# A change to a kernel

A Trainium2 kernel in raw Bass. Each change is traced through the code before it is run; then its result is given, and at the end why.

## The inputs

From the reference program:

~~~python
kernel_name = 'mk_flamingo_gated_d4_seqx_r4_97f1f4'
~~~

The reference program's inputs, by name, type and shape:

~~~text
x: float32 [2, 1024, 256]
ctx_1024: float32 [2, 77, 256]
mask_Bx1x1xS2_fk0: float32 [2, 1, 1, 77]
mask_BxS2_bf1: bool [2, 77]
mask_BxS2_bk0: bool [2, 77]
g_xattn: float32 [4]
g_ffn: float32 [4]
L0_xattn_Wq: float32 [256, 256]
L0_xattn_bq: float32 [256]
L0_xattn_Wk: float32 [256, 256]
L0_xattn_bk: float32 [256]
L0_xattn_Wv: float32 [256, 256]
L0_xattn_bv: float32 [256]
L0_xattn_Wo: float32 [256, 256]
L0_xattn_bo: float32 [256]
L0_ffn_routing_token: float32 [256]
L0_ffn_light_gamma: float32 [256]
L0_ffn_light_w1: float32 [256, 128]
L0_ffn_light_b1: float32 [128]
L0_ffn_light_w2: float32 [128, 256]
L0_ffn_light_b2: float32 [256]
L0_ffn_heavy_gamma: float32 [256]
L0_ffn_heavy_w1: float32 [256, 1024]
L0_ffn_heavy_b1: float32 [1024]
L0_ffn_heavy_w2: float32 [1024, 256]
L0_ffn_heavy_b2: float32 [256]
L1_xattn_g_x: float32 [256]
L1_xattn_b_x: float32 [256]
L1_xattn_g_l: float32 [256]
L1_xattn_b_l: float32 [256]
L1_xattn_Wq: float32 [256, 1024]
L1_xattn_Wkv: float32 [256, 2048]
L1_xattn_Wout: float32 [1024, 256]
L1_xattn_g_o: float32 [256]
L1_xattn_b_o: float32 [256]
L1_ffn_w1: float32 [1024, 256]
L1_ffn_conv_w: float32 [1024, 1, 3]
L1_ffn_conv_b: float32 [1024]
L1_ffn_w2: float32 [256, 1024]
L2_xattn_Wq: float32 [256, 256]
L2_xattn_bq: float32 [256]
L2_xattn_Wk: float32 [256, 256]
L2_xattn_bk: float32 [256]
L2_xattn_Wv: float32 [256, 256]
L2_xattn_bv: float32 [256]
L2_xattn_Wo: float32 [256, 256]
L2_xattn_bo: float32 [256]
L2_ffn_wg: float32 [8, 256]
L2_ffn_bg: float32 [8]
L2_ffn_Wgate: float32 [8, 1024, 256]
L2_ffn_Wup: float32 [8, 1024, 256]
L2_ffn_Wdown: float32 [8, 256, 1024]
L3_xattn_ln_x_g: float32 [256]
L3_xattn_ln_x_b: float32 [256]
L3_xattn_ln_l_g: float32 [256]
L3_xattn_ln_l_b: float32 [256]
L3_xattn_q_gamma: float32 [64]
L3_xattn_k_gamma: float32 [64]
L3_xattn_W_q: float32 [256, 256]
L3_xattn_W_kv: float32 [256, 512]
L3_xattn_W_out: float32 [256, 256]
L3_xattn_b_out: float32 [256]
L3_ffn_ln1_w: float32 [256]
L3_ffn_ln1_b: float32 [256]
L3_ffn_w_qkv: float32 [256, 768]
L3_ffn_w_proj: float32 [256, 256]
L3_ffn_ln2_w: float32 [256]
L3_ffn_ln2_b: float32 [256]
L3_ffn_gate_w: float32 [256, 8]
L3_ffn_gate_b: float32 [8]
L3_ffn_w1: float32 [8, 256, 1024]
L3_ffn_w2: float32 [8, 1024, 256]
~~~

## The kernel

This version passes the check below. Parts that the changes do not touch are left out, as marked.

~~~python
from collections import deque
from contextlib import ExitStack
import concourse.bass as bass
from concourse import mybir
import numpy as np
P = 128
B, S, D = 2, 1024, 256
TOK = B * S
KD = D // P
NT = S // P
TT = TOK // P
CH = 512
NC = TOK // CH
CT = CH // P
SC = 77
F32 = mybir.dt.float32
BF16 = mybir.dt.bfloat16
U32 = mybir.dt.uint32
U8 = mybir.dt.uint8
ALU = mybir.AluOpType
ACT = mybir.ActivationFunctionType
AX = mybir.AxisListType
EPS = 1e-5
# ... lines 24 to 29 stand in the diff
        self.base = turn * per_pass if per_pass else 0
    def add(self, ins):
        self.n += 1
        ins.then_inc(self.sem, 1)
    def wait(self, passed=None):
        if passed is None:
            self.eng.wait_ge(self.sem, self.base + self.n)
        else:
            pause(self.eng, self.sem, self.base + self.n, passed)
    def close(self):
        assert self.n == self.per_pass, f"{self.n} steps, {self.per_pass} declared"
def pause(eng, sem, value, passed):
    eng.wait_ge(sem, value)
    eng.sem_inc(passed, 1)
def tiles_of(dram, first, n):
    return dram[bass.ds(first, n * P), :].rearrange("(t p) d -> p t d", p=P)
def row_tile(dram, parts):
    return dram.partition_broadcast(parts)
class Consts:
    def __init__(self, nc):
        self.nc, self.taken = nc, []
    def semaphore(self, name):
        self.taken.append(self.nc.alloc_semaphore(name))
# ... lines 53 to 55 left out
        self.nc.all_engine_barrier()
        self.taken = []
def slot_units(top):
# ... lines 59 to 65 stand in the diff
    c = Consts(nc)
    def sb(name, shape, dt=F32):
        return ctx.enter_context(nc.sbuf_tensor(name, shape, dt))
# ... lines 69 to 75 stand in the diff
    c.x = sb("x", [P, TT, D])
# ... lines 77 to 97 stand in the diff
            step.wait()
            step.add(pool.memset(c.half64[0:64, 0:64], 1.0))
            step.add(pool.memset(c.half64[64:128, 64:128], 1.0))
# ... lines 101 to 107 left out
        def _(act):
            act.wait_ge(gates_loaded, 32)
            nc.scalar.activation(c.gates[:], c.gates[:], ACT.Tanh).then_inc(gates_done, 1)
# ... lines 111 to 113 left out
def norm_stats(nc, dve, step, x, stats, mv, n, parts=P):
# ... lines 115 to 119 left out
def norm_apply(nc, dve, step, out, x, mv, rstd, std, n, parts=P):
# ... lines 121 to 126 left out
def plan_cross(units):
# ... lines 128 to 200 left out
    events += [("value", units - 1), ("sums", units - 1)]
    ends = [(rings[i][0], rings[i][1], TT - CT + i) for i in range(3)] + [(0, None, TT - 1)]
    events += [("early", *e) for e in ends]
# ... lines 204 to 210 stand in the diff
    plan = plan_cross(U)
    act_jobs = [(e[3], *e[4:]) for e in plan if e[0] == "job"]
# ... lines 213 to 215 left out
    with ExitStack() as ctx:
        def sb(n, shape, dt=F32):
            return ctx.enter_context(nc.sbuf_tensor(f"{name}_{n}", shape, dt))
        slots = ctx.enter_context(nc.psum_tensor(f"{name}_slots", [P, 4, 512], F32))
        ring = ctx.enter_context(nc.psum_tensor(f"{name}_ring", [P, 3, 512], F32))
# ... lines 221 to 224 left out
        x, xn, xT = c.x, sb("xn", [P, 2, CT, D]), sb("xT", [P, KD, TOK])
        stats, mv = sb("stats", [P, CT, 6]), sb("mv", [P, NC, CT, 2])
        size, lean, power = sb("size", [P, NC, CT]), sb("lean", [P, NC, CT]), sb("power", [P, CT])
# ... lines 228 to 234 left out
        W = sb("W", [P, 4, 4, P])
        probs = sb("probs", [P, PROBS, 2, 2 * CH])
        raw = [sb(f"raw{i}", [P, CH]) for i in range(2)]
        turned, inv, rsum = sb("turned", [P, CH]), sb("inv", [P, CH // 32]), sb("rsum", [P, CH])
# ... lines 239 to 252 left out
        def _(sp):
            def load_x(n):
                sp.dma_start(x[:, n * CT:(n + 1) * CT, :], tiles_of(x_in, n * CH, CT)).then_inc(x_loaded[n], 16)
            if x_in is not None:
                load_x(0)
            sp.dma_start(cT[:], ctx_t.rearrange("(k p) n -> p k n", p=P)).then_inc(s["c_loaded"], 16)
            sp.dma_start(wk[:], w["k"]).then_inc(s["k_loaded"], 16)
            if mask is not None:
                sp.dma_start(mask_in[:], mask.rearrange("b n -> (b n)").unsqueeze(0)).then_inc(s["mask_loaded"], 16)
# ... lines 262 to 264 left out
            sp.dma_start(bv[:], w["bv"].unsqueeze(0)).then_inc(s["v_loaded"], 16)
# ... lines 266 to 272 left out
        def _(pool):
            step = Tally(pool, s["pool_step"])
            pool.memset(ones_row[:], 1.0).then_inc(s["rows_set"], 1)
            if mask is not None:
                pool.memset(mask_rows[:], 0.0).then_inc(s["rows_set"], 1)
                pool.wait_ge(s["rows_set"], 2)
                pool.memset(mask_rows[:].rearrange("p (j d) -> p j d", d=32)[:, :, 17:20], 1.0).then_inc(s["rows_set"], 1)
# ... lines 280 to 288 stand in the diff
                step.add(pool.tensor_scalar(size[:, n, :], var, EPS, None, ALU.add))
                step.wait()
                step.add(pool.tensor_tensor(size[:, n, :], size[:, n, :], power[:], ALU.pow))
                step.wait()
                step.add(pool.tensor_tensor(lean[:, n, :], mean, size[:, n, :], ALU.mult))
                step.wait()
                pool.tensor_scalar(lean[:, n, :], lean[:, n, :], -1.0, None, ALU.mult).then_inc(s["size_ready"], 1)
# ... lines 296 to 301 left out
            def scale(u):
# ... lines 303 to 317 left out
        def _(pe):
# ... lines 319 to 349 left out
            def maxima(banks, u, step):
# ... lines 351 to 355 left out
                for t in range(4):
                    for e in range(2):
                        j = 2 * step + e
                        rows = slice(32 * j, 32 * j + 32)
# ... lines 360 to 367 left out
            def scores(u):
# ... lines 369 to 375 left out
                for j in range(4):
                    rows = slice(32 * j, 32 * j + 32)
# ... lines 378 to 552 left out
def plan_self(units, steps):
# ... lines 554 to 595 left out
    order = [2 * s + h for h in range(2) for s in range(steps // 2)]
# ... lines 597 to 655 left out
def self16(nc, c, name, w, ln):
# ... lines 657 to 667 left out
    with ExitStack() as ctx:
        def sb(n, shape, dt=F32):
            return ctx.enter_context(nc.sbuf_tensor(f"{name}_{n}", shape, dt))
        slots = ctx.enter_context(nc.psum_tensor(f"{name}_slots", [P, 4, 512], F32))
        ring = ctx.enter_context(nc.psum_tensor(f"{name}_ring", [P, 3, 512], F32))
# ... lines 673 to 676 left out
        x, xn, xT = c.x, sb("xn", [P, 2, CT, D]), sb("xT", [P, KD, TOK])
        stats, mv = sb("stats", [P, CT, 6]), sb("mv", [P, NC, CT, 2])
        size, lean, size1, lean1 = sb("size", [P, NC, CT]), sb("lean", [P, NC, CT]), sb("size1", [P, NC, CT]), sb("lean1", [P, NC, CT])
# ... lines 680 to 687 left out
        W = sb("W", [P, 2, 4, P])
        probs = sb("probs", [P, PROBS, 2, S])
        raw = [sb(f"raw{i}", [P, CH]) for i in range(2)]
        turned, inv, rsum = sb("turned", [P, CH]), sb("inv", [P, CH // 32]), sb("rsum", [P, CH])
# ... lines 692 to 711 left out
        def _(pool):
# ... lines 713 to 767 left out
            def scale(u):
# ... lines 769 to 783 left out
        def _(pe):
# ... lines 785 to 808 left out
            def maxima(banks, u, k):
# ... lines 810 to 812 left out
                for e in range(2):
                    j = 2 * (k // 2 % 2) + e
                    rows = slice(32 * j, 32 * j + 32)
# ... lines 816 to 822 left out
            def scores(n, u, i):
# ... lines 824 to 831 left out
                for j in range(4):
                    rows = slice(32 * j, 32 * j + 32)
# ... lines 834 to 1006 left out
def plan64(pairs, rms):
# ... lines 1008 to 1011 left out
    events, slot, ring, n_max, n_turn = [], 0, 0, 0, 0
# ... lines 1013 to 1019 left out
        for at, k, after in waiting[:n]:
# ... lines 1021 to 1028 left out
        for at in ready[:n]:
# ... lines 1030 to 1046 left out
    for kind in ("q", "k", "c") + (("qs", "ks", "cs") if rms else ()):
# ... lines 1048 to 1063 left out
    for at in range(phases):
# ... lines 1065 to 1129 left out
def cross64(nc, c, name, w_qkv, w_o, gate, ctx_in, mask, mask_t, ln, rms=None, out_ln=None, out_b=None, x_copy=None):
# ... lines 1131 to 1134 left out
    HALF = S // 2
# ... lines 1136 to 1147 left out
    with ExitStack() as ctx:
        def sb(n, shape, dt=F32):
            return ctx.enter_context(nc.sbuf_tensor(f"{name}_{n}", shape, dt))
        x, lT = c.x, sb("lT", [P, KD, TOK])
        slots = ctx.enter_context(nc.psum_tensor(f"{name}_slots", [P, 4, 512], F32))
        ring = ctx.enter_context(nc.psum_tensor(f"{name}_ring", [P, RING, 512], F32))
# ... lines 1154 to 1157 left out
        xn = sb("xn", [P, 2, CT, D])
        stats, mv = sb("stats", [P, CT, 6]), sb("mv", [P, NC, CT, 2])
        size, lean = sb("size", [P, NC, CT]), sb("lean", [P, NC, CT])
# ... lines 1161 to 1171 left out
        tops, top = sb("tops", [P, 2 * NT, 3]), sb("top", [P, 2 * NT])
        W = sb("W", [P, 2 * NT, 64], BF16)
# ... lines 1174 to 1176 left out
        turned, inv = sb("turned", [P, HALF]), sb("inv", [P, HALF // 32])
# ... lines 1178 to 1579 left out
        def _(dve):
# ... lines 1581 to 1647 left out
            def turn(n, at, lo, hi, used):
                tiles = [a.rearrange("p (e t) k -> p e t k", e=2)[:, :, lo:hi, :] for a in (tops[:], W[:])]
# ... lines 1650 to 1689 left out
            def close(n, m):
                chunk, part = x[:, n * CT:(n + 1) * CT, :], acc[:, n * CT:(n + 1) * CT, :]
# ... lines 1692 to 1777 left out
def ffn0(nc, c, name, gate, io):
    DH = io["l0_w1h"].shape[1]
    MH = DH // P
# ... lines 1781 to 1784 left out
    ROUNDS, CENTRES, SPAN = (21, 21, 7), (52.0, 52.0, 0.0), 27.0
    TINY = 1e-24 * EPS / D
    plan = plan0(MH, ROUNDS)
    LAST = sum(ROUNDS)
    with ExitStack() as ctx:
        def sb(n, shape, dt=F32):
            return ctx.enter_context(nc.sbuf_tensor(f"{name}_{n}", shape, dt))
        x, xn, xT = c.x, sb("xn", [P, TT, D]), sb("xT", [P, KD, TOK])
        stats, mv = sb("stats", [P, CT, 6]), sb("mv", [P, NC, CT, 2])
        size, lean, ratio = sb("size", [P, NC, CT]), sb("lean", [P, NC, CT]), sb("ratio", [P, NC, CT])
        floor, down, up = sb("floor", [P, NC, CT]), sb("down", [P, CT]), sb("up", [P, CT])
# ... lines 1796 to 1804 left out
        top, lift, least, part = sb("top", [P, B]), sb("lift", [P, B]), sb("least", [P, B, NT]), sb("part", [P, B])
        total, half, total_ln, na = sb("total", [P, B]), sb("half", [P, B]), sb("total_ln", [P, B]), sb("na", [P, B])
# ... lines 1807 to 1811 left out
        rows = ctx.enter_context(nc.psum_tensor(f"{name}_rows", [P, 4, 512], F32))
# ... lines 1813 to 1976 left out
        def _(act):
# ... lines 1978 to 1993 left out
            def light(n):
# ... lines 1995 to 1997 left out
                nc.scalar.activation(yl[n % 2][:].rearrange("p t d -> p (t d)"), out[:].rearrange("p t d -> p (t d)"), ACT.Copy,
                                     scale=gate_col).then_inc(s["light_kept"], 1)
            def heavy(n):
                act.wait_ge(s["heavy_psum"], n + 1)
                nc.scalar.activation(yh[:, n * CT:(n + 1) * CT, :].rearrange("p t d -> p (t d)"), out[:].rearrange("p t d -> p (t d)"), ACT.Copy,
                                     scale=gate_col).then_inc(s["heavy_kept"], 1)
# ... lines 2004 to 2032 left out
        def _(dve):
# ... lines 2034 to 2044 left out
            def dot(n):
# ... lines 2046 to 2055 left out
                cols = slice(n % 2 * CT, (n % 2 + 1) * CT)
# ... lines 2057 to 2108 left out
            def rank(b):
                tiles = slice(b * NT, (b + 1) * NT)
# ... lines 2111 to 2187 left out
def ffn1(nc, c, name, gate, io):
    DH = io["l1_w1"].shape[1]
    MH = DH // P
# ... lines 2191 to 2193 left out
    whole = [g < MH // 2 or g >= MH and g % 2 == 0 for g in range(G)]
    def tapped(g):
        return 2 * whole[:g].count(False)
    with ExitStack() as ctx:
        def sb(n, shape, dt=F32):
            return ctx.enter_context(nc.sbuf_tensor(f"{name}_{n}", shape, dt))
        x, xn, xq = c.x, sb("xn", [P, 2, CT, D]), sb("xq", [P, KD, TOK], BF16)
        stats, mv, power = sb("stats", [P, CT, 6]), sb("mv", [P, NC, CT, 2]), sb("power", [P, CT])
        size, lean = sb("size", [P, NC, CT]), sb("lean", [P, NC, CT])
        top, scale, step_size = sb("top", [P, CT]), sb("scale", [P, CT]), sb("step_size", [P, TT])
        w = [sb("w1", [P, KD * DH]), sb("w2", [P, MH * D])]
        wt = [sb("w1t", [P, KD, DH], BF16), sb("w2t", [P, MH, D], BF16)]
        part, mean, unit = sb("part", [P, 2]), sb("mean", [P, 2]), sb("unit", [P, 2])
# ... lines 2207 to 2214 left out
        def ps(n, shape):
            return ctx.enter_context(nc.psum_tensor(f"{name}_{n}", shape, F32))
        up, mixed, rows, misc = [ps(n, [P, 2, 512]) for n in ("up", "mixed", "rows", "misc")]
# ... lines 2218 to 2261 left out
        def _(pe):
            def total(i):
# ... lines 2264 to 2370 left out
        def _(act):
# ... lines 2372 to 2394 left out
            def silu(g, half):
# ... lines 2396 to 2402 left out
                nc.scalar.activation(act_out[g % KEEP][:, half * CH:(half + 1) * CH], mixed[:, half, :], ACT.Silu, bias=conv[:, g % MH, 3:4]).then_inc(s["silu_done"], 1)
# ... lines 2404 to 2409 left out
            def floor(b, m):
                a, n = act_out[(b * MH + m) % KEEP], b * MH + m
                act.wait_ge(s["shifted"], n + 1)
                nc.scalar.activation(a[:], a[:], ACT.Relu, bias=whole_part[:, 1:2]).then_inc(s["floored"], 1)
                act.wait_ge(s["floored"], n + 1)
                nc.scalar.activation(hq[:, b, m, :], a[:], ACT.Identity, bias=whole_part[:, 2:3]).then_inc(s["hq_ready"], 1)
# ... lines 2416 to 2431 left out
        def _(dve):
# ... lines 2433 to 2443 left out
            def quantise(n):
                chunk, cols = xn[:, n % 2, :, :], slice(n * CT, (n + 1) * CT)
# ... lines 2446 to 2460 left out
            def add_weights(i):
                dve.wait_ge(s["w2_loaded" if i else "w1_loaded"], 16)
                nc.vector.tensor_reduce(part[:, i:i + 1], w[i][:], AX.X, ALU.add, apply_absolute_value=True).then_inc(s["part_ready"], 1)
            def ternary(i):
                dve.wait_ge(s["total_psum"], i + 1)
                nc.vector.tensor_scalar(mean[:, i:i + 1], rows[:, i, 0:1], 1.0 / (D * DH), 1e-5, ALU.mult, ALU.max).then_inc(s["mean_ready"], 1)
# ... lines 2467 to 2551 left out
def moe(nc, c, name, x_out, gate, top, io, w, ln=None, base=None):
    E = EXPERTS
    DH = w["gate"].shape[1] // KD
    MH = DH // P
    ST = SLOTS // P
    tiles, UNITS = slot_tiles(top), slot_units(top)
    TILES, LAST = len(tiles), UNITS - 1
    assert tiles[0] == (0, 2) and tiles[-1] == (LAST, 1)
    up = "up" in w
# ... lines 2561 to 2573 stand in the diff
        tile_no, part_no = sb("tile_no", [P, TILES, 2]), sb("part_no", [P, 1])
        lg, rank = sb("lg", [P, TT, E]), sb("rank", [P, TT, E])
        cmp_ = sb("cmp", [P, E, NT, E])
        sel, slot, wt = sb("sel", [P, TT, E]), sb("slot", [P, TT, E]), sb("wt", [P, TT, E])
        lead, total = sb("lead", [P, TT]), sb("total", [P, TT])
        rows_of_e, count = sb("rows_of_e", [P, E]), sb("count", [P, 2, E])
        ends = [sb(f"ends{i}", [P, 2, E // 2 + E]) for i in range(2)]
        beyond, to_single = sb("beyond", [P, TT, E]), sb("to_single", [P, E])
        run = [sb(f"run{i}", [P, NT + TT, E]) for i in range(2)]
        passed_e = sb("passed_e", [P, TILES, 2, E - 1])
        expert = sb("expert", [P, TILES])
        expert_row = sb("expert_row", [P, TILES], U32)
        at, at_row = sb("at", [P, top, TT]), sb("at_row", [P, top, TT], U32)
# ... lines 2587 to 2598 stand in the diff
        if ln is not None:
            lnw = sb("lnw", [P, KD, 2])
# ... lines 2601 to 2617 stand in the diff
        block = ctx.enter_context(nc.Block())
        @block.sync
        def _(sp):
            for dst, src in consts:
                sp.dma_start(dst[:], src).then_inc(s["r_loaded"], 16)
            if base is not None:
                sp.wait_ge(c.base_stored, 16 * NC)
                sp.dma_start(base_sb[:], tiles_of(base, 0, TT)).then_inc(s["base_loaded"], 16)
# ... lines 2626 to 2645 stand in the diff
                    sp.dma_start(tiles_of(x_out, n * CH, CT), x[:, n * CT:(n + 1) * CT, :]).then_inc(s["stored"], 16)
                sp.wait_ge(s["stored"], 16 * NC)
        @block.gpsimd
        def _(pool):
            def fetch_hid(v):
                for n in weight_names[:-1]:
                    pool.indirect_dma_start(wb[v % 2][n][:], None, w[n],
                                            bass.IndirectOffsetOnAxis(expert_row[:, v:v + 1], 0)).then_inc(s[f"hid_w_loaded{v % 2}"], 16)
            def fetch_down(v):
                pool.indirect_dma_start(wb[v % 2]["down"][:], None, w["down"],
                                        bass.IndirectOffsetOnAxis(expert_row[:, v:v + 1], 0)).then_inc(s[f"down_w_loaded{v % 2}"], 16)
            pool.memset(zero_w[:], 0.0).then_inc(s["zeros_set"], 1)
            pool.memset(zero_x[:], 0.0).then_inc(s["zeros_set"], 1)
            for i in range(2):
                pool.memset(run[i][:, 0:NT, :], 0.0).then_inc(s["edges_set"], 1)
                pool.memset(ends[i][:, :, 0:E // 2], 0.0).then_inc(s["edges_set"], 1)
# ... lines 2662 to 2664 left out
            for n in range(NC):
                pool.wait_ge(s["var_ready"], n + 1)
                pool_step.add(pool.tensor_scalar(size[:, n, :], mv[:, n, :, 1], EPS, None, ALU.add))
                pool_step.wait()
                pool_step.add(pool.tensor_tensor(size[:, n, :], size[:, n, :], power[:], ALU.pow))
                pool_step.wait()
# ... lines 2671 to 2705 stand in the diff
                pe.wait_ge(s["xn_act"], n + 1)
                pe.wait_ge(s["xn_dve"], n + 1)
                if n >= 2:
                    pe.wait_ge(s["xT_ready"], n - 1)
                for k in range(KD):
                    for t in range(CT):
                        at_col = (2 * (n % 2) + k) * CH + t * P
                        last = nc.tensor.transpose(flat_hid[:, at_col:at_col + P], xn[:, n * CT + t, k * P:(k + 1) * P], c.ident[:])
                last.then_inc(s["chunk_turned"], 1)
            def logits(n):
                if n == 0:
                    pe.wait_ge(s["r_loaded"], n_cst)
# ... lines 2718 to 2720 left out
                for t in range(CT):
                    for k in range(KD):
                        last = nc.tensor.matmul(lg_ps[n][:, t * E:(t + 1) * E], xT[:, k, (n * CT + t) * P:(n * CT + t + 1) * P], wr[:, k, :],
                                                start=k == 0, stop=k == KD - 1)
# ... lines 2725 to 2736 stand in the diff
            pe.wait_ge(s["sel_ready"], 2)
# ... lines 2738 to 2746 stand in the diff
                last.then_inc(s["turned"], 1)
            def hidden(v):
                i, cols = v % 2, tiles[v][1] * P
                pe.wait_ge(s["xgt_ready"], v * KD + KD)
                pe.wait_ge(s[f"hid_w_loaded{i}"], 16 * (n_w - 1) * (v // 2 + 1))
                for m in range(MH):
# ... lines 2753 to 2758 left out
                    last.then_inc(s["hid_ready"], 1)
            def down(v, t):
                i = v % 2
                if t == 0:
                    pe.wait_ge(s[f"down_w_loaded{i}"], 16 * (v // 2 + 1))
                    pe.wait_ge(s["y_ready"], v + 1)
                for k in range(MH):
                    if t == 0:
                        pe.wait_ge(s["h_ready"], v * MH + HID + k + 1)
                    last = nc.tensor.matmul(out_ps[i][:, t, :], hh[:, k, t * P:(t + 1) * P], wb[i]["down"][:, k * D:(k + 1) * D],
# ... lines 2769 to 2785 stand in the diff
                    down(v, 1)
        @block.scalar
        def _(act):
# ... lines 2789 to 2795 stand in the diff
                    act.wait_ge(s["r_loaded"], n_cst)
                act.wait_ge(s["chunk_turned"], n + 1)
                for k in range(KD):
                    to, at_col = xT[:, k, n * CH:(n + 1) * CH], (2 * (n % 2) + k) * CH
                    if ln is None:
                        ins = nc.scalar.activation(to, flat_hid[:, at_col:at_col + CH], ACT.Copy)
                    else:
                        ins = nc.scalar.activation(to, flat_hid[:, at_col:at_col + CH], ACT.Identity, scale=lnw[:, k, 0:1], bias=lnw[:, k, 1:2])
# ... lines 2804 to 2809 left out
            if top > 1:
                act.wait_ge(s["shift_ready"], 2)
                nc.scalar.activation(wt[:], wt[:], ACT.Exp).then_inc(s["ex_ready"], 1)
            def spread(v):
                to, cols = xgT[v % 2], tiles[v][1] * P
                act.wait_ge(s["turned"], v + 1)
# ... lines 2816 to 2822 left out
            for v in range(TILES):
                cols = tiles[v][1] * P
                for m in range(MH):
                    act.wait_ge(s["hid_ready"], v * MH + m + 1)
                    if up:
                        if m >= 2:
                            act.wait_ge(s["h_ready"], v * MH + HID + m - 1)
                        nc.scalar.activation(sg[:, m % 2, 0:cols], hid[:, m % HID, 0, 0:cols], ACT.Silu).then_inc(s["silu_done"], 1)
                    else:
                        nc.scalar.activation(hh[:, m, 0:cols], hid[:, m % HID, 0, 0:cols], ACT.Gelu_apprx_tanh).then_inc(s["h_ready"], 1)
                if v + 1 < TILES:
                    spread(v + 1)
        @block.vector
        def _(dve):
# ... lines 2837 to 2844 stand in the diff
                for t in range(CT):
                    step.add(nc.vector.bn_stats(stats[:, t, :], x[:, n * CT + t, :]))
                step.wait()
                for t in range(CT):
                    ins = nc.vector.bn_aggr(mv[:, n, t, :], stats[:, t, :])
                ins.then_inc(s["var_ready"], 1)
# ... lines 2851 to 2857 stand in the diff
                    dve.wait_ge(s["r_loaded"], n_cst)
                dve.wait_ge(s["lg_psum"], n + 1)
                nc.vector.tensor_tensor(lg[:, n * CT:(n + 1) * CT, :], lg_ps[n][:, 0:CT * E].rearrange("p (t e) -> p t e", e=E),
                                        br[:].unsqueeze(1).broadcast_to([P, CT, E]), ALU.add).then_inc(s["lg_ready"], 1)
            def choose(h):
                part = slice(h * NT, (h + 1) * NT)
                here = lg[:, part, :]
# ... lines 2865 to 2875 left out
                nc.vector.tensor_scalar(sel[:, part, :], rank[:, part, :], top - 0.5, None, ALU.is_lt).then_inc(s["sel_ready"], 1)
                if top > 1:
                    nc.vector.tensor_tensor(wt[:, part, :], here, lead[:, part].unsqueeze(2).broadcast_to([P, NT, E]), ALU.subtract).then_inc(s["shift_ready"], 1)
# ... lines 2879 to 2936 left out
            step.add(nc.vector.scalar_tensor_tensor(beyond[:], beyond[:], 0.0, to_single[:].unsqueeze(1).broadcast_to([P, TT, E]), ALU.is_ge, ALU.mult))
            step.wait()
            nc.vector.tensor_copy(expert_row[:], expert[:]).then_inc(s["rows_ready"], 1)
            step.add(nc.vector.tensor_tensor(slot[:], slot[:], beyond[:], ALU.add))
            step.wait()
            step.add(nc.vector.tensor_tensor(rank[:], rank[:], slot[:], ALU.add))
            step.wait()
# ... lines 2944 to 2949 stand in the diff
                step.wait()
# ... lines 2951 to 2974 stand in the diff
                    for m in range(MH):
# ... lines 2976 to 2990 stand in the diff
                        ins = nc.vector.scalar_tensor_tensor(x[:, t, :], yg[:, t, j, :], scale, x[:, t, :], ALU.mult, ALU.add)
                        if j < top - 1 or t < (n + 1) * CT - 1:
                            step.add(ins)
                    if j == top - 1:
                        ins.then_inc(s["out_ready"], 1)
def pack64(wq, wk, wv, wo):
    pairs = wq.shape[1] // P
# ... lines 2998 to 3000 left out
def pack16(wq, bq, wk, bk, wv, bv, wo, bo):
# ... lines 3002 to 3006 left out
    bias = [padded((zero if v is None else v).reshape(1, D)).reshape(16, 32) for v in (bq, bk)]
# ... lines 3008 to 3013 left out
    packed = {"q": by_partition(padded(wq)), "k": by_partition(padded(wk)), "v": by_partition(wv), "o": by_partition(out.reshape(2 * D, D)),
              "bqk": np.concatenate([b.reshape(4, P).T for b in bias], 1)}
    if bv is not None:
        row = padded(bv.reshape(1, D)).reshape(16, 32)
        row[:, 16] = 1.0
        packed["v"], packed["bv"] = by_partition(padded(wv)), row.reshape(2 * D)
    return packed
def pack_experts(w):
# ... lines 3022 to 3029 stand in the diff
def by_partition(w):
    return w.reshape(-1, P, w.shape[1]).transpose(1, 0, 2)
def kernel(**inputs):
    import concourse.bacc as _bacc
    from concourse.bass_utils import run_bass_kernel_spmd as _run
    a = {k: np.ascontiguousarray(v) for k, v in inputs.items()}
    arrays = lay_out(a)
    nc = _bacc.Bacc("TRN2", target_bir_lowering=False, num_devices=1)
    io = {}
    feed = {}
    for n, v in arrays.items():
        v = np.ascontiguousarray(v)
        feed[f"in_{n}"] = v
        io[n] = nc.dram_tensor(f"in_{n}", v.shape, mybir.dt.from_np(v.dtype), kind="ExternalInput").ap()
    io["out"] = nc.dram_tensor("out_0", (TOK, D), F32, kind="ExternalOutput").ap()
    io["x6"] = nc.dram_tensor("x_6", (TOK, D), F32, kind="Internal").ap()
    program(nc, io)
    r = _run(nc, [feed], core_ids=[0])
    return r.results[0]["out_0"].reshape(B, S, D)
def weights(io, name):
    return {k[len(name) + 1:]: v for k, v in io.items() if k.startswith(name + "_")}
def program(nc, io):
# ... lines 3052 to 3058 stand in the diff
        cross64(nc, c, "l1x", io["l1_qkv"], io["l1_wo"], 1, io["ctx"], io["mask1"], io["mask1_t"], io["l1_ln"],
                    out_ln=(io["l1_go"], io["l1_bo"]))
# ... lines 3061 to 3063 left out
        cross16(nc, c, "l2x", None, weights(io, "l2x"), 2, io["ctx_t"])
# ... lines 3065 to 3074 left out
def lay_out(a):
    arrays = {"x": a["x"].reshape(TOK, D), "ctx": a["ctx_1024"].reshape(B * SC, D), "ctx_t": a["ctx_1024"].reshape(B * SC, D).T,
# ... lines 3077 to 3122 left out
~~~

## The check

Each version is built for the chip and then run in the instruction-level simulator with its race detector on. The run must end, and the outputs must be finite and agree with the reference within bounds. A version can fail by a data race, a semaphore race, a deadlock, NaN or inf, wrong values, a read of memory that it has not written, or a refusal by the build. The simulator fills memory that was never written with NaN and refuses most reads of bytes that still belong to an earlier tile. The race detector takes semaphore waits and drains, with what follows from them, as order. Queue order serves between TensorE's matmuls and transposes, except in the row-tile case below; on another engine it does not order a compute instruction's write after an earlier compute instruction's read, whatever the distance. It also counts as data races, when nothing orders them, two engines on one PSUM bank and 32-partition quadrant, reads included; two matmuls from different row tiles of one tiling mode into one bank and quadrant; and two Pool instructions in which different Q7 cores both read or both write the same 16 partitions, the cores being counted from each operand's start partition. A wait on an engine's compute instruction covers its earlier compute instructions. Most reads of SBUF or PSUM bytes last written under another tensor's name are refused, padding included.

## Change 1, to the kernel above

~~~diff
--- before.py
+++ after.py
@@ -24,6 +24,7 @@
 EXPERTS = 8
 SLOTS = 256
 ROUND = 1.5 * 2.0 ** 23
+ROW = D + 16
 class Tally:
     def __init__(self, eng, sem, per_pass=0, turn=0):
         self.eng, self.sem, self.per_pass, self.n = eng, sem, per_pass, 0
@@ -59,7 +60,14 @@
     return (TOK * top + EXPERTS * (P - 1)) // P
 def slot_tiles(top):
     pairs = (slot_units(top) - EXPERTS + 1) // 2
-    return [(2 * j, 2) for j in range(pairs)] + [(2 * pairs + k, 1) for k in range(EXPERTS - 1)]
+    order, singles = [(2 * j, 2) for j in range(pairs)], [(2 * pairs + k, 1) for k in range(EXPERTS - 1)]
+    tiles = [order[0], singles.pop(0)] if top > 1 else [order[0]]
+    each = (pairs - 1) // len(singles)
+    first = pairs - each * len(singles)
+    tiles += order[1:first]
+    for k, single in enumerate(singles):
+        tiles += order[first + k * each:first + (k + 1) * each] + [single]
+    return tiles
 class Kept:
     pass
 def setup(nc, ctx, io):
@@ -69,7 +77,7 @@
     c.ident = sb("ident", [P, P])
     c.ones = sb("ones", [P, P])
     c.earlier = sb("earlier", [P, P])
-    c.zeros = sb("zeros", [P, D])
+    c.empty = sb("empty", [P, ROW])
     c.eps = sb("eps", [P, 1])
     c.gates = sb("gates", [P, 8])
     c.half64 = sb("half64", [P, P])
@@ -77,21 +85,23 @@
     gates_loaded = c.semaphore("gates_loaded")
     consts_step = c.semaphore("consts_step")
     gates_done = c.semaphore("gates_done")
-    c.cleared = nc.alloc_semaphore("cleared")
+    c.cleared, c.spare_loaded = nc.alloc_semaphore("cleared"), nc.alloc_semaphore("spare_loaded")
     c.base_stored = nc.alloc_semaphore("base_stored")
-    io["slots_in"] = nc.dram_tensor("slots_in", (slot_units(2) * P, D), F32, kind="Internal").ap()
-    io["slots_out"] = nc.dram_tensor("slots_out", (slot_units(2) * P, D), F32, kind="Internal").ap()
+    for top in (1, 2):
+        io[f"slots_in{top}"] = nc.dram_tensor(f"slots_in{top}", (slot_units(top) * P, ROW), F32, kind="Internal").ap()
+    io["rows_out"] = nc.dram_tensor("rows_out", (2 * TOK + P, D), F32, kind="Internal").ap()
     with nc.Block() as block:
         @block.sync
         def _(sp):
             sp.dma_start(c.gates[:, 0:4], row_tile(io["g_xattn"], P)).then_inc(gates_loaded, 16)
             sp.dma_start(c.gates[:, 4:8], row_tile(io["g_ffn"], P)).then_inc(gates_loaded, 16)
+            sp.dma_start(c.empty[:, D:], io["spare_rows"]).then_inc(c.spare_loaded, 16)
         @block.gpsimd
         def _(pool):
             step = Tally(pool, consts_step)
             step.add(pool.memset(c.ident[:], 0.0))
             step.add(pool.memset(c.ones[:], 1.0))
-            step.add(pool.memset(c.zeros[:], 0.0))
+            step.add(pool.memset(c.empty[:, 0:D], 0.0))
             step.add(pool.memset(c.earlier[:], 1.0))
             step.add(pool.memset(c.eps[:], EPS))
             step.add(pool.memset(c.half64[:], 0.0))
@@ -204,7 +214,7 @@
     events += [("part", 0, units - 1), ("part", 1, units - 1)]
     events += [("late", e[0], None, e[2]) for e in ends]
     return events
-def cross16(nc, c, name, x_in, w, gate, ctx_t, mask=None, slots_out=None):
+def cross16(nc, c, name, x_in, w, gate, ctx_t, mask=None, to_clear=()):
     QUADS, PROBS, QS = 4, 2, 4
     U = NC * QUADS
     NK = B * SC
@@ -280,9 +290,11 @@
             step.add(pool.memset(power[:], -0.5))
             pool.memset(W[:], 0.0).then_inc(s["W_set"], 1)
             step.wait()
-            if slots_out is not None:
-                pool.dma_start(slots_out.rearrange("(n p) d -> p n d", p=P),
-                               c.zeros[:].unsqueeze(1).broadcast_to([P, slots_out.shape[0] // P, D])).then_inc(c.cleared, 16)
+            if to_clear:
+                pool.wait_ge(c.spare_loaded, 16)
+            for rows in to_clear:
+                pool.dma_start(rows.rearrange("(n p) d -> p n d", p=P),
+                               c.empty[:].unsqueeze(1).broadcast_to([P, rows.shape[0] // P, ROW])).then_inc(c.cleared, 16)
             def norm(n):
                 mean, var = mv[:, n, :, 0], mv[:, n, :, 1]
                 pool.wait_ge(s["var_ready"], n + 1)
@@ -2561,13 +2573,15 @@
     n_w = 3 if up else 2
     HID = 4
     FAR = float(2 * UNITS * P)
-    slots_in, slots_out = io["slots_in"][0:UNITS * P, :], io["slots_out"][0:UNITS * P, :]
+    slots_in, rows_out = io[f"slots_in{top}"], io["rows_out"]
+    PICKED = top
+    pick_cols = sum(n for _, n in tiles[:PICKED]) * P
     with ExitStack() as ctx:
         def sb(n, shape, dt=F32):
             return ctx.enter_context(nc.sbuf_tensor(f"{name}_{n}", shape, dt))
         def ps(n, shape):
             return ctx.enter_context(nc.psum_tensor(f"{name}_{n}", shape, F32))
-        x, xn, xT = c.x, sb("xn", [P, TT, D]), sb("xT", [P, KD, TOK])
+        x, xn, xT = c.x, sb("xn", [P, TT, ROW]), sb("xT", [P, KD, TOK])
         stats, mv, power = sb("stats", [P, CT, 6]), sb("mv", [P, NC, CT, 2]), sb("power", [P, CT])
         size, lean = sb("size", [P, NC, CT]), sb("lean", [P, NC, CT])
         wr, br = sb("wr", [P, KD, E]), sb("br", [P, E])
@@ -2587,12 +2601,16 @@
         share = sb("share", [P, top, TT])
         weight_names = ("gate", "up", "down") if up else ("gate", "down")
         wb = [{n: sb(f"{n}{i}", [P, w[n].shape[1]]) for n in weight_names} for i in range(2)]
-        xg = [sb(f"xg{i}", [P, ST, D]) for i in range(2)]
+        xg = [sb(f"xg{i}", [P, ST, ROW]) for i in range(2)]
         xgT = [sb(f"xgT{i}", [P, KD, SLOTS]) for i in range(2)]
         hh = sb("hh", [P, MH, SLOTS])
         sg = sb("sg", [P, 2, SLOTS])
         y = [sb(f"y{i}", [P, ST, D]) for i in range(2)]
         yg = sb("yg", [P, TT, top, D])
+        row_no, slot_no = sb("row_no", [P, TT]), sb("slot_no", [P, pick_cols])
+        pick_to = sb("pick_to", [P, PICKED, ST, 16])
+        to_row = sb("to_row", [P, TILES, ST], U32)
+        picks = [yg[:, :, j, 0:tiles[j][1] * P] for j in range(PICKED)]
         zero_w, zero_x = sb("zero_w", [P, P], BF16), sb("zero_x", [P, CH], BF16)
         if base is not None:
             base_sb = sb("base", [P, TT, D])
@@ -2601,17 +2619,18 @@
         hid = ps("hid", [P, HID, 2, SLOTS])
         turn = ps("turn", [P, KD, SLOTS])
         out_ps = [ps(f"out{i}", [P, ST, D]) for i in range(2)]
-        routed = ps("routed", [P, 4, TT * E])
+        routed = ps("routed", [P, 2, TT * E])
         flat_hid = hid[:].rearrange("p a b n -> p (a b n)")
         lg_ps = [o[:].rearrange("p a n -> p (a n)") for o in (turn, *out_ps, turn)]
         names = ("r_loaded base_loaded zeros_set edges_set pool_step var_ready size_ready xn_act xn_dve chunk_turned xT_ready lg_psum lg_ready step shift_ready ex_ready sel_ready rank_psum "
-                 "rows_ready slots_ready scattered0 scattered1 "
+                 "rows_ready slots_ready picked0 picked1 ids_set ids_moved ids_taken pick_to_loaded last_stored scattered0 scattered1 "
                  "hid_w_loaded0 hid_w_loaded1 down_w_loaded0 down_w_loaded1 xg_loaded0 xg_loaded1 turned xgt_ready hid_ready silu_done h_ready down_done y_ready "
                  "y_stored0 y_stored1 share_ready added out_ready stored").split()
         s = {n: c.semaphore(f"{name}_{n}") for n in names}
         gathered = [[c.semaphore(f"{name}_gathered{j}{n}") for n in range(NC)] for j in range(top)]
         consts = [(wr, io[f"{name}_wr"].rearrange("(k p) e -> p k e", p=P)), (br, row_tile(io[f"{name}_br"], P)),
-                  (tile_no, row_tile(io[f"tile_numbers{top}"], P).rearrange("p (t a) -> p t a", a=2)), (part_no, io["part_numbers"])]
+                  (tile_no, row_tile(io[f"tile_numbers{top}"], P).rearrange("p (t a) -> p t a", a=2)), (part_no, io["part_numbers"]),
+                  (row_no, io["row_numbers"]), (slot_no, row_tile(io[f"slot_numbers{top}"], P))]
         if ln is not None:
             consts.append((lnw, ln))
         n_cst = 16 * len(consts)
@@ -2626,20 +2645,27 @@
             def load(v):
                 first, n = tiles[v]
                 sp.dma_start(xg[v % 2][:, 0:n, :], tiles_of(slots_in, first * P, n)).then_inc(s[f"xg_loaded{v % 2}"], 16)
-            def store(v):
-                first, n = tiles[v]
-                sp.dma_start(tiles_of(slots_out, first * P, n), y[v % 2][:, 0:n, :]).then_inc(s[f"y_stored{v % 2}"], 16)
             sp.wait_ge(s["scattered0"], 16 * TT)
-            load(0)
             if top > 1:
                 sp.wait_ge(s["scattered1"], 16 * TT)
-            load(1)
-            for v in range(TILES):
-                if v + 2 < TILES:
-                    sp.wait_ge(s["turned"], v + 1)
-                    load(v + 2)
-                sp.wait_ge(s["y_ready"], v + 3)
-                store(v)
+            load(PICKED)
+            load(PICKED + 1)
+            for v in range(PICKED):
+                first, n = tiles[v]
+                sp.dma_start(pick_to[:, v, 0:n, :], tiles_of(slots_in, first * P, n)[:, :, D:]).then_inc(s["pick_to_loaded"], 16)
+            for v in range(PICKED, TILES - 2):
+                sp.wait_ge(s["turned"], v + 1)
+                sp.wait_ge(s["ids_taken"], v + 1)
+                load(v + 2)
+            def collect(j):
+                for n in range(NC):
+                    sp.dma_start(yg[:, n * CT:(n + 1) * CT, j, :], tiles_of(rows_out, j * TOK + n * CH, CT)).then_inc(gathered[j][n], 16)
+            for i in range(2):
+                sp.wait_ge(s[f"y_stored{i}"], 16 * sum(n for v, (_, n) in enumerate(tiles[:-1]) if v % 2 == i))
+            if top > 1:
+                collect(0)
+            sp.wait_ge(s["last_stored"], 16)
+            collect(top - 1)
             if x_out is not None:
                 for n in range(NC):
                     sp.wait_ge(s["out_ready"], n + 1)
@@ -2671,35 +2697,54 @@
                 pool_step.add(pool.tensor_tensor(lean[:, n, :], mv[:, n, :, 0], size[:, n, :], ALU.mult))
                 pool_step.wait()
                 pool.tensor_scalar(lean[:, n, :], lean[:, n, :], -1.0, None, ALU.mult).then_inc(s["size_ready"], 1)
+            pool.wait_ge(s["r_loaded"], n_cst)
+            pool.tensor_copy(xn[:, :, D:], row_no[:].unsqueeze(2).broadcast_to([P, TT, ROW - D])).then_inc(s["ids_set"], 1)
+            def scatter(j, t):
+                pool.indirect_dma_start(slots_in, bass.IndirectOffsetOnAxis(at_row[:, j, t:t + 1], 0), xn[:, t, :], None).then_inc(s[f"scattered{j}"], 16)
             pool.wait_ge(s["rows_ready"], 1)
             fetch_hid(0)
             fetch_down(0)
-            pool.wait_ge(c.cleared, 16)
+            pool.wait_ge(c.cleared, 32)
+            pool.wait_ge(s["ids_set"], 1)
             pool.wait_ge(s["slots_ready"], 1)
             for t in range(TT):
-                pool.indirect_dma_start(slots_in, bass.IndirectOffsetOnAxis(at_row[:, 0, t:t + 1], 0), xn[:, t, :], None).then_inc(s["scattered0"], 16)
-            fetch_hid(1)
+                if top == 1 and t == TT // 2:
+                    fetch_hid(1)
+                scatter(0, t)
+            if top > 1:
+                fetch_hid(1)
             fetch_down(1)
             if top > 1:
+                pool.wait_ge(s["scattered0"], 16 * TT)
+                pool.tensor_scalar(xn[:, :, D:], xn[:, :, D:], float(TOK), None, ALU.add).then_inc(s["ids_moved"], 1)
+                pool.wait_ge(s["ids_moved"], 1)
                 pool.wait_ge(s["slots_ready"], 2)
                 for t in range(TT):
-                    pool.indirect_dma_start(slots_in, bass.IndirectOffsetOnAxis(at_row[:, 1, t:t + 1], 0), xn[:, t, :], None).then_inc(s["scattered1"], 16)
-            for v in range(2, TILES):
-                pool.wait_ge(s["hid_ready"], (v - 1) * MH)
-                fetch_hid(v)
-                pool.wait_ge(s["down_done"], v - 1)
-                fetch_down(v)
-            if top > 1:
-                pool.wait_ge(s["y_stored0"], 16 * (TILES // 2 + 1))
-                pool.wait_ge(s["y_stored1"], 16 * (TILES // 2 + 1))
-                for t in range(TT):
-                    pool.indirect_dma_start(yg[:, t, 0, :], None, slots_out[0:LAST * P, :],
-                                            bass.IndirectOffsetOnAxis(at_row[:, 0, t:t + 1], 0)).then_inc(gathered[0][t // CT], 16)
-            pool.wait_ge(s["y_stored0"], 16 * (TILES // 2 + 2))
-            pool.wait_ge(s["y_stored1"], 16 * (TILES // 2 + 1))
-            for t in range(TT):
-                pool.indirect_dma_start(yg[:, t, top - 1, :], None, slots_out,
-                                        bass.IndirectOffsetOnAxis(at_row[:, top - 1, t:t + 1], 0)).then_inc(gathered[top - 1][t // CT], 16)
+                    scatter(1, t)
+            def take_ids(v):
+                n = tiles[v][1]
+                if v < PICKED:
+                    pool.wait_ge(s["pick_to_loaded"], 16 * PICKED)
+                    ids = pick_to[:, v, 0:n, 0]
+                else:
+                    pool.wait_ge(s[f"xg_loaded{v % 2}"], 16 * ((v - PICKED) // 2 + 1))
+                    ids = xg[v % 2][:, 0:n, D]
+                pool.tensor_copy(to_row[:, v, 0:n], ids).then_inc(s["ids_taken"], 1)
+            for v in range(TILES):
+                if v >= PICKED:
+                    take_ids(v)
+                if v + 2 < TILES:
+                    pool.wait_ge(s["hid_ready"], (v + 1) * MH)
+                    fetch_hid(v + 2)
+                    pool.wait_ge(s["down_done"], v + 1)
+                    fetch_down(v + 2)
+                if v < PICKED:
+                    take_ids(v)
+                pool.wait_ge(s["ids_taken"], v + 1)
+                pool.wait_ge(s["y_ready"], v + 3)
+                for t in range(tiles[v][1]):
+                    pool.indirect_dma_start(rows_out, bass.IndirectOffsetOnAxis(to_row[:, v, t:t + 1], 0), y[v % 2][:, t, :],
+                                            None).then_inc(s["last_stored" if v == TILES - 1 else f"y_stored{v % 2}"], 16)
         @block.tensor
         def _(pe):
             def turn_chunk(n):
@@ -2725,12 +2770,13 @@
                 last.then_inc(s["lg_psum"], 1)
             def keep_busy(n):
                 for _ in range(n):
-                    nc.tensor.matmul(routed[:].rearrange("p a n -> p (a n)"), zero_w[:], zero_x[:], start=True, stop=True)
+                    nc.tensor.matmul(out_ps[1][:].rearrange("p a n -> p (a n)"), zero_w[:], zero_x[:], start=True, stop=True)
             pe.wait_ge(s["zeros_set"], 2)
             keep_busy(16)
             turn_chunk(0)
             for n in range(NC):
-                keep_busy(6)
+                if n < 2:
+                    keep_busy(6)
                 if n + 1 < NC:
                     turn_chunk(n + 1)
                 logits(n)
@@ -2738,9 +2784,19 @@
             flat = sel[:].rearrange("p t e -> p (t e)")
             nc.tensor.matmul(routed[:, 1, :], c.ones[:], flat, start=True, stop=True)
             nc.tensor.matmul(routed[:, 0, :], c.earlier[:], flat, start=True, stop=True).then_inc(s["rank_psum"], 1)
+            keep_busy(24)
+            def pick(v):
+                cols = tiles[v][1] * P
+                for k in range(KD):
+                    for t in range(TT):
+                        if k == 0:
+                            pe.wait_ge(s[f"picked{v}"], t + 1)
+                        last = nc.tensor.matmul(turn[:, k, 0:cols], xn[:, t, k * P:(k + 1) * P], picks[v][:, t, :],
+                                                start=t == 0, stop=t == TT - 1)
+                last.then_inc(s["turned"], 1)
             def turn_tile(v):
                 i = v % 2
-                pe.wait_ge(s[f"xg_loaded{i}"], 16 * (v // 2 + 1))
+                pe.wait_ge(s[f"xg_loaded{i}"], 16 * ((v - PICKED) // 2 + 1))
                 for k in range(KD):
                     for t in range(tiles[v][1]):
                         last = nc.tensor.transpose(turn[:, k, t * P:(t + 1) * P], xg[i][:, t, k * P:(k + 1) * P], c.ident[:])
@@ -2769,17 +2825,21 @@
                                             start=k == 0, stop=k == MH - 1)
                 if t == tiles[v][1] - 1:
                     last.then_inc(s["down_done"], 1)
-            turn_tile(0)
+            pick(0)
             for v in range(TILES):
                 hidden(v)
-                if tiles[v][1] == 1:
+                if v + 1 < PICKED:
+                    pick(v + 1)
+                    down(v, 0)
+                    down(v, 1)
+                elif v + 1 == PICKED:
+                    for t in range(tiles[v][1]):
+                        down(v, t)
+                    turn_tile(v + 1)
+                elif tiles[v][1] == 1:
                     if v + 1 < TILES:
                         turn_tile(v + 1)
                     down(v, 0)
-                elif v == 0:
-                    down(v, 0)
-                    down(v, 1)
-                    turn_tile(v + 1)
                 else:
                     down(v, 0)
                     turn_tile(v + 1)
@@ -2789,7 +2849,7 @@
             def normalise(n):
                 act.wait_ge(s["size_ready"], n + 1)
                 for t in range(n * CT, n * CT + 2):
-                    ins = nc.scalar.activation(xn[:, t, :], x[:, t, :], ACT.Identity, scale=size[:, n, t % CT:t % CT + 1], bias=lean[:, n, t % CT:t % CT + 1])
+                    ins = nc.scalar.activation(xn[:, t, 0:D], x[:, t, :], ACT.Identity, scale=size[:, n, t % CT:t % CT + 1], bias=lean[:, n, t % CT:t % CT + 1])
                 ins.then_inc(s["xn_act"], 1)
             def keep_x(n):
                 if n == 0:
@@ -2837,8 +2897,6 @@
             step = Tally(dve, s["step"])
             dve.sem_inc(s["h_ready"], HID)
             dve.sem_inc(s["y_ready"], 2)
-            for i in range(2):
-                dve.sem_inc(s[f"y_stored{i}"], 16)
             def norm(n):
                 if n:
                     dve.wait_ge(s["var_ready"], n)
@@ -2851,7 +2909,7 @@
             def normalise(n):
                 dve.wait_ge(s["size_ready"], n + 1)
                 for t in range(n * CT + 2, (n + 1) * CT):
-                    ins = nc.vector.tensor_scalar(xn[:, t, :], x[:, t, :], size[:, n, t % CT:t % CT + 1], lean[:, n, t % CT:t % CT + 1], ALU.mult, ALU.add)
+                    ins = nc.vector.tensor_scalar(xn[:, t, 0:D], x[:, t, :], size[:, n, t % CT:t % CT + 1], lean[:, n, t % CT:t % CT + 1], ALU.mult, ALU.add)
                 ins.then_inc(s["xn_dve"], 1)
             def add_bias(n):
                 if n == 0:
@@ -2944,6 +3002,8 @@
             step.add(nc.vector.tensor_reduce(at[:, 0, :], rank[:], AX.X, ALU.min))
             step.wait()
             nc.vector.tensor_copy(at_row[:, 0, :], at[:, 0, :]).then_inc(s["slots_ready"], 1)
+            for t in range(TT):
+                nc.vector.tensor_scalar(picks[0][:, t, :], slot_no[:, 0:SLOTS], at[:, 0, t:t + 1], None, ALU.is_equal).then_inc(s["picked0"], 1)
             if top > 1:
                 dve.wait_ge(s["shift_ready"], 2)
                 step.add(nc.vector.tensor_tensor(lg[:], slot[:], sel[:], ALU.mult))
@@ -2951,24 +3011,13 @@
                 step.add(nc.vector.tensor_reduce(at[:, 1, :], lg[:], AX.X, ALU.max))
                 step.wait()
                 nc.vector.tensor_copy(at_row[:, 1, :], at[:, 1, :]).then_inc(s["slots_ready"], 1)
-            if top > 1:
-                dve.wait_ge(s["ex_ready"], 1)
-                step.add(nc.vector.tensor_tensor(wt[:], wt[:], sel[:], ALU.mult))
-                step.wait()
-                step.add(nc.vector.tensor_reduce(total[:], wt[:], AX.X, ALU.add))
-                step.wait()
-                step.add(nc.vector.reciprocal(total[:], total[:]))
-                step.wait()
-                step.add(nc.vector.tensor_scalar(total[:], total[:], c.gates[:, gate:gate + 1], None, ALU.mult))
-                step.wait()
-                step.add(nc.vector.tensor_tensor(wt[:], wt[:], total[:].unsqueeze(2).broadcast_to([P, TT, E]), ALU.mult))
-                for j in range(top):
-                    step.wait()
-                    step.add(nc.vector.tensor_tensor(lg[:], slot[:], at[:, j, :].unsqueeze(2).broadcast_to([P, TT, E]), ALU.is_equal))
-                    step.wait()
-                    step.add(nc.vector.tensor_tensor(lg[:], lg[:], wt[:], ALU.mult))
-                    step.wait()
-                    step.add(nc.vector.tensor_reduce(share[:, j, :], lg[:], AX.X, ALU.add))
+            for v in range(1, PICKED):
+                cols = slot_no[:, SLOTS:]
+                for t in range(TT):
+                    step.add(nc.vector.tensor_scalar(picks[v][:, t, :], cols, at[:, 0, t:t + 1], None, ALU.is_equal))
+                step.wait()
+                for t in range(TT):
+                    nc.vector.scalar_tensor_tensor(picks[v][:, t, :], cols, at[:, 1, t:t + 1], picks[v][:, t, :], ALU.is_equal, ALU.add).then_inc(s[f"picked{v}"], 1)
             for v in range(TILES):
                 n = tiles[v][1]
                 if up:
@@ -2976,15 +3025,34 @@
                         dve.wait_ge(s["silu_done"], v * MH + m + 1)
                         nc.vector.tensor_tensor(hh[:, m, 0:n * P], sg[:, m % 2, 0:n * P], hid[:, m % HID, 1, 0:n * P], ALU.mult).then_inc(s["h_ready"], 1)
                 dve.wait_ge(s["down_done"], v + 1)
-                dve.wait_ge(s[f"y_stored{v % 2}"], 16 * (v // 2 + 1))
+                if v >= 2:
+                    dve.wait_ge(s[f"y_stored{v % 2}"], 16 * sum(size for u, (_, size) in enumerate(tiles[:v]) if u % 2 == v % 2))
                 nc.vector.tensor_copy(y[v % 2][:, 0:n, :], out_ps[v % 2][:, 0:n, :]).then_inc(s["y_ready"], 1)
+                if v == 0 and top > 1:
+                    dve.wait_ge(s["ex_ready"], 1)
+                    step.add(nc.vector.tensor_tensor(wt[:], wt[:], sel[:], ALU.mult))
+                    step.wait()
+                    step.add(nc.vector.tensor_reduce(total[:], wt[:], AX.X, ALU.add))
+                    step.wait()
+                    step.add(nc.vector.reciprocal(total[:], total[:]))
+                    step.wait()
+                    step.add(nc.vector.tensor_scalar(total[:], total[:], c.gates[:, gate:gate + 1], None, ALU.mult))
+                    step.wait()
+                    step.add(nc.vector.tensor_tensor(wt[:], wt[:], total[:].unsqueeze(2).broadcast_to([P, TT, E]), ALU.mult))
+                    for j in range(top):
+                        step.wait()
+                        step.add(nc.vector.tensor_tensor(lg[:], slot[:], at[:, j, :].unsqueeze(2).broadcast_to([P, TT, E]), ALU.is_equal))
+                        step.wait()
+                        step.add(nc.vector.tensor_tensor(lg[:], lg[:], wt[:], ALU.mult))
+                        step.wait()
+                        step.add(nc.vector.tensor_reduce(share[:, j, :], lg[:], AX.X, ALU.add))
             g = c.gates[:, gate:gate + 1]
             if base is not None:
                 dve.wait_ge(s["base_loaded"], 16)
                 step.add(nc.vector.scalar_tensor_tensor(x[:], x[:], g, base_sb[:], ALU.mult, ALU.add))
             for j in range(top):
                 for n in range(NC):
-                    dve.wait_ge(gathered[j][n], 16 * CT)
+                    dve.wait_ge(gathered[j][n], 16)
                     step.wait()
                     for t in range(n * CT, (n + 1) * CT):
                         scale = share[:, j, t:t + 1] if top > 1 else g
@@ -3022,8 +3090,11 @@
     e, rows, n = w.shape
     return w.reshape(e, rows // P, P, n).transpose(0, 2, 1, 3).reshape(e * P, rows // P * n)
 def numbers():
-    arrays = {"part_numbers": (np.arange(P, dtype=np.float32) - (EXPERTS - 1) * P).reshape(P, 1)}
+    part = np.arange(P, dtype=np.float32).reshape(P, 1)
+    arrays = {"part_numbers": part - (EXPERTS - 1) * P, "spare_rows": np.repeat(part + 2 * TOK, ROW - D, 1),
+              "row_numbers": part + P * np.arange(TT, dtype=np.float32)}
     for top in (1, 2):
+        arrays[f"slot_numbers{top}"] = np.concatenate([np.arange(first * P, (first + n) * P, dtype=np.float32) for first, n in slot_tiles(top)[:top]])
         at = np.array([first + n - 1 for first, n in slot_tiles(top)], np.float32)
         arrays[f"tile_numbers{top}"] = np.stack([at / 2, slot_units(top) - 1 - at], 1).reshape(-1)
     return arrays
@@ -3052,7 +3123,7 @@
     with ExitStack() as ctx:
         c = setup(nc, ctx, io)
         io["scratch"] = nc.dram_tensor("scratch", (TT, P), F32, kind="Internal").ap()
-        cross16(nc, c, "l0x", io["x"], weights(io, "l0x"), 0, io["ctx_t"], mask=io["mask0"], slots_out=io["slots_in"])
+        cross16(nc, c, "l0x", io["x"], weights(io, "l0x"), 0, io["ctx_t"], mask=io["mask0"], to_clear=(io["slots_in2"], io["slots_in1"]))
         c.end_stage()
         ffn0(nc, c, "l0f", 4, io)
         c.end_stage()
~~~

### Trace

1. Hunks in order.
- `ROW = D + 16` is 272. `slot_tiles` interleaves singles with pairs.
- `setup`: `c.empty` [P,272], `c.spare_loaded`, DRAM `slots_in1`, `slots_in2` and `rows_out` (4224 rows).
- `cross16`: two clearing DMAs on `c.cleared`.
- `moe` buffers: `xn` and `xg` widened; `row_no`, `slot_no`, `pick_to`, `to_row` and `picks` (views of `yg`) added; `routed` halved; semaphores and two constants added.
- SP: loads from tile `PICKED`, `pick_to` loads, `collect`.
- Pool: ids, scatters, `take_ids`, scatter of `y`.
- PE: `keep_busy` on `out_ps[1]`, `pick`, reordered loop.
- ACT/DVE: `xn[:, t, 0:D]`, picks, moved share block, `y_stored` waits.
- Host: new number arrays. `program`: `to_clear`.

2. Tile lists. For top=1, units = 3064//128 = 23 and pairs = 8. `each` = 7//7 = 1 and `first` = 1, so the list is (0,2), then seven of pair+single: 15 tiles ending (22,1). For top=2, units = 39 and pairs = 16. The list starts (0,2),(32,1); six singles remain, `each` = 2, `first` = 4, giving 2+3+18 = 23 tiles ending (38,1). Both satisfy `assert tiles[0] == (0, 2) and tiles[-1] == (LAST, 1)`. `tile_numbers` follows the same function. The expert computation is left out and is not guessed at.

3. Are the ids written before use? `spare_rows` is (128,16) with value 4096+p. The Pool waits `c.spare_loaded` ≥ 16 before clearing, and the memset of `c.empty[:, 0:D]` lies in the setup block. The 272-wide broadcast matches the DRAM rows, and `c.cleared` ≥ 32 covers both DMAs. Token ids are p+128t, which matches `tiles_of`. The largest spare row is 4223, below 4224.

4. Are `xn` ids overwritten while a scatter reads them? For top=2, `pool.wait_ge(s["scattered0"], 16 * TT)` stands at the full 256 before the in-place add, and `ids_moved` is waited before `scatter(1, t)`. ACT, DVE and PE touch only columns 0:D. That place is ordered.

5. Picks. `picks[0]` is [P,16,256]; `picks[1]` is [P,16,128] because tile 1 has one unit. `slot_no` is 384 wide for top=2, and `slot_no[:, SLOTS:]` is 128 wide with numbers 4096..4223. Its load is under `r_loaded` at `n_cst`, which the DVE waited in `add_bias(0)`. `at` is followed by `step.wait()` before either comparison. The in-place pass for v=1 has a `step.wait()` between the two writes. Could at[1] fall in tile 0, which tests only at[0]? at[1] is the larger slot, so both would be in one expert's tile, while a token takes distinct experts.

6. The matmul has K = tokens, M = 128 features, N = 256 or 128. Group k=0 ends before k=1 issues `start`; the flag clears only bits by the Trainium skill's PSUM page, so the k=0 data stays. `pick(1)` overwrites `turn` after `hidden(0)` waits `xgt_ready` ≥ KD, so the spread has read it. `pick(0)` follows `sel_ready` ≥ 2, after the DVE read of `lg_ps[3]`. Padding slots give zero columns.

7. Does `keep_busy` collide on `out_ps[1]`? It is `lg_ps[2]`. The loop runs it only for n = 0 and 1, before `logits(2)`. The 24 later ones follow `sel_ready` ≥ 2, which covers the DVE read. `down(1)` comes later on the PE. `routed` is not written while the DVE reads it. PSUM stays at hid 4, turn 1, out 2, routed 1.

8. Loads. SP loads tiles 2 and 3 for top=2; at v=2 it waits `turned` ≥ 3 and `ids_taken` ≥ 3, then fills `xg[0]` with tile 4. `turn_tile(4)` waits 16*((4-2)//2+1) = 32, correct. For top=1, tile 1 waits `xg_loaded1` ≥ 16. The last trip is v = TILES-3, loading TILES-1.

9. Deadlock? `turn_tile(4)` on the PE precedes the end of `down(3)`. It needs `ids_taken` ≥ 3, made by the Pool at the head of iteration 2, after the store of tile 1. That needs `y_ready` for tile 1, after `down(1)`, which the PE issued before `hidden(2)`. No cycle. Weights for v+2 are fetched after `hid_ready` (v+1)*MH and `down_done` v+1. The interleaved singles change no term.

10. `y` reuse. The DVE for tile v waits all increments of earlier tiles of its parity: v=2, top=2 gives 32; v=3 gives 16. The next increments on that semaphore need this tile's `y_ready`, so no wait can be met by foreign ones. The final waits exclude the last tile, which uses `last_stored`. Removing the `sem_inc` of 16 is matched by `if v >= 2`.

11. `yg` is overwritten by `collect` while PE picks read it? SP waits `y_stored` for all earlier tiles, and these stores follow `down_done`, after every pick on the PE. `gathered` now gets one DMA each, and the wait is 16.

12. `collect(0)` runs beside the last tile's scatter. Rows below 2048 carry at[0] ids; at[0] cannot lie in unit 38, since at[1] is larger and of another expert. By actual rows they are disjoint. A static view of the scatter's destination would overlap, but the passing version already ran `load(0)` after only `scattered0`, beside `scattered1` scatters into the same tensor, so such a view would have refused it.

13. Do scatters of `y` overlap each other? Padding slots of different units share row 4096+p. Top=1 has 2944-2048 = 896 padding slots over 128 spare rows. Same-parity tiles are ordered by step 10, but tile v against v+1, and t=0 against t=1, are not; the Trainium skill's DMA page gives no order between DMAs. No one reads these rows, so values are safe. Whether the detector resolves indirect destination rows is not shown: the earlier scatters had unique rows. This stays open as a possible write-write race.

14. Moved share block. It runs after tile 0's `y` copy; `slot`, `sel`, `at` and `wt` are not rewritten in between, and the last `step.add` is covered by `step.wait()` in the gather loop. `rows_out` rows 0..2047 (and 2048..4095 for top=2) are all written before `collect` reads them.

15. Operands. Pool copies f32 to U32 in SBUF; PSUM is not touched. SBUF growth is about 3.3 KiB and the total cannot be formed. Other uses of `c.zeros` would be in left-out lines.

16. Weighing: values, waits and counts close. The riskiest access is the scatter of `y` into `rows_out`; its live rows are closed by unique ids and the `y_stored`/`last_stored` waits, its spare rows only by nobody reading them. The forecast is a pass, with a data race on the spare rows as the main alternative.

Verdict before the run: it passes the check (chance of passing: 66 in 100).

### Result

The version failed with a data race.

~~~text
RaceCondition: Single-core race (core 0)
WRITE(rows_out) without proper synchronization with prior op WRITE(rows_out) that updates l2f_y_stored1 to 208, but this WRITE only waited on l2f_y_stored1 >= 176 since its last clear or decrement (8 increments before that are not counted). Both are SDMA packets (numbered per (queue, engine) ring, over the whole run, in the order their producers registered them): prior is packet #115 on SWDGE queue 0 (qPoolDynamic) engine 11; current is packet #119 on SWDGE queue 0 (qPoolDynamic) engine 11: same ring (engine 11), but no packet from #115 up to (not including) #119 carries DMB or WB, and a bit o [cut]
Prior Instruction I-15365 :  PL DMACopy out=[dt.float32@rows_out_set:[[256, 4224], [1, 256]]] in=[dt.float32@l2f_y1_set+256:[[512, 128], [1, 256]], dt.uint32@l2f_to_row_set+31:[[46, 128], [1, 1]], R[Pool_last_index_15363]] queue=qPoolDynamic mode=Copy oob_is_err=True cce_op=AluOpType.bypass single_packet=False ant_dge_precooked=False  update:S[l2f_y_stored1]+=16
Current Instruction I-15383 :  PL DMACopy out=[dt.float32@rows_out_set:[[256, 4224], [1, 256]]] in=[dt.float32@l2f_y0_set:[[512, 128], [1, 256]], dt.uint32@l2f_to_row_set+32:[[46, 128], [1, 1]], R[Pool_last_index_15381]] queue=qPoolDynamic mode=Copy oob_is_err=True cce_op=AluOpType.bypass single_packet=False ant_dge_precooked=False  update:S[l2f_y_stored0]+=16
~~~

## Trying a fix

Step 13 found this fault. I-15365 stores y1's second unit through `to_row` column 31 (tile 15, count 13*16 = 208); I-15383 stores tile 16 through column 32, ordered only behind 176. Both can name row 4096+p. A repair must give every padding slot its own row.

~~~diff
--- before.py
+++ after.py
@@ -78,5 +78,5 @@
     c.ones = sb("ones", [P, P])
     c.earlier = sb("earlier", [P, P])
-    c.empty = sb("empty", [P, ROW])
+    c.empty = sb("empty", [P, D])
     c.eps = sb("eps", [P, 1])
     c.gates = sb("gates", [P, 8])
@@ -90,5 +90,5 @@
     for top in (1, 2):
         io[f"slots_in{top}"] = nc.dram_tensor(f"slots_in{top}", (slot_units(top) * P, ROW), F32, kind="Internal").ap()
-    io["rows_out"] = nc.dram_tensor("rows_out", (2 * TOK + P, D), F32, kind="Internal").ap()
+    io["rows_out"] = nc.dram_tensor("rows_out", (2 * TOK + slot_units(2) * P, D), F32, kind="Internal").ap()
     with nc.Block() as block:
         @block.sync
@@ -96,5 +96,6 @@
             sp.dma_start(c.gates[:, 0:4], row_tile(io["g_xattn"], P)).then_inc(gates_loaded, 16)
             sp.dma_start(c.gates[:, 4:8], row_tile(io["g_ffn"], P)).then_inc(gates_loaded, 16)
-            sp.dma_start(c.empty[:, D:], io["spare_rows"]).then_inc(c.spare_loaded, 16)
+            for top in (1, 2):
+                sp.dma_start(io[f"slots_in{top}"][:, D:], io["spare_rows"][0:slot_units(top) * P, :]).then_inc(c.spare_loaded, 16)
         @block.gpsimd
         def _(pool):
@@ -292,8 +293,8 @@
             step.wait()
             if to_clear:
-                pool.wait_ge(c.spare_loaded, 16)
+                pool.wait_ge(c.spare_loaded, 32)
             for rows in to_clear:
-                pool.dma_start(rows.rearrange("(n p) d -> p n d", p=P),
-                               c.empty[:].unsqueeze(1).broadcast_to([P, rows.shape[0] // P, ROW])).then_inc(c.cleared, 16)
+                pool.dma_start(rows.rearrange("(n p) d -> p n d", p=P)[:, :, 0:D],
+                               c.empty[:].unsqueeze(1).broadcast_to([P, rows.shape[0] // P, D])).then_inc(c.cleared, 16)
             def norm(n):
                 mean, var = mv[:, n, :, 0], mv[:, n, :, 1]
@@ -3092,5 +3093,6 @@
 def numbers():
     part = np.arange(P, dtype=np.float32).reshape(P, 1)
-    arrays = {"part_numbers": part - (EXPERTS - 1) * P, "spare_rows": np.repeat(part + 2 * TOK, ROW - D, 1),
+    spare = np.arange(2 * TOK, 2 * TOK + slot_units(2) * P, dtype=np.float32).reshape(-1, 1)
+    arrays = {"part_numbers": part - (EXPERTS - 1) * P, "spare_rows": np.repeat(spare, ROW - D, 1),
               "row_numbers": part + P * np.arange(TT, dtype=np.float32)}
     for top in (1, 2):
~~~

Each padding slot now carries 4096 plus its slot number, at most 9087, below the 9088 rows of `rows_out` and exact in float32. Stores of different tiles and of the two units of one tile then name different rows. The Pool waits for both id loads before clearing columns 0:D, and scatters come later in its program. New risks are the two DRAM to DRAM copies being refused and a fault that the race hid, such as wrong values; both weigh little. Chance of passing: 85 in 100.

The patched version passed the check.

The run confirms the cure: with a row per padding slot the race is gone (the patched version was not run on a chip). "A repair must give every padding slot its own row" is too strong: a completion wait between stores that share a row would also do. The patch gives up 4864 more rows in `rows_out`, and both clears now wait for both id loads; that wait could stand in `moe`, before the scatters.

## Why change 1 failed

The rule is the checker's: unordered writes to the same bytes race. By the message and the DMA page, sharing a queue or ring does not put one write's landing before the other's. Before the change, `store(v)` copied each unit to its own rows of `slots_out`, so padding slots met nowhere.

On a chip the order is equally open, but `collect` reads only rows below 4096, so by the code no result would change (not run).

The trace in hindsight. Step 13 found the shared rows and the missing order between tile v and v+1, then left it open: "Whether the detector resolves indirect destination rows is not shown". Step 12 had already supplied the answer. The passing kernel issues 16 `slots_in` scatters with no wait between them; a detector that took the whole destination would have refused them, so it goes by actual rows. With actual rows, 896 padding slots on 128 spare rows make sharing unavoidable, and nothing in the printed code keeps the sharers out of adjacent tiles.

Step 16 then set "nobody reading them" against the race. That argument protects values; the stated check refuses two unordered writes whether or not anyone reads the bytes.

The count of 896 holds for top=2 as well: 39*128 - 4096. Tile lists and semaphore totals in steps 2, 8 and 10 recount correctly.

To carry over. When padding entries of an indirect scatter get a dummy destination, check that the dummy rows are distinct across all DMAs not ordered by a completion wait. That nobody reads them settles the values, not the write-write race.
